# A change to a kernel

A Trainium2 kernel in raw Bass. Each change is traced through the code before it is run; then its result is given, and at the end why.

## The inputs

The reference program's inputs, by name, type and shape:

~~~text
x: float32 [6250, 256]
src: int32 [100000]
dst: int32 [100000]
edge_type_8: int32 [100000]
L0_gnn_W1: float32 [256, 128]
L0_gnn_b1: float32 [128]
L0_gnn_W2: float32 [128, 256]
L0_gnn_b2: float32 [256]
L0_ffn_router_w: float32 [8, 256]
L0_ffn_w1: float32 [8, 256, 256]
L0_ffn_b1: float32 [8, 256]
L0_ffn_w2: float32 [8, 256, 256]
L0_ffn_b2: float32 [8, 256]
L1_gnn_W: float32 [8, 256, 256]
L1_gnn_attn_src: float32 [8, 32]
L1_gnn_attn_dst: float32 [8, 32]
L1_ffn_Wr: float32 [256, 8]
L1_ffn_br: float32 [8]
L1_ffn_W1: float32 [8, 256, 512]
L1_ffn_b1: float32 [8, 512]
L1_ffn_W2: float32 [8, 512, 256]
L1_ffn_b2: float32 [8, 256]
L1_ffn_gamma: float32 [256]
L1_ffn_beta: float32 [256]
~~~

## The kernel

This version passes the check below. Parts that the changes do not touch are left out, as marked.

~~~python
from contextlib import ExitStack
import concourse.bass as bass
from concourse import mybir
ALU = mybir.AluOpType
ACT = mybir.ActivationFunctionType
F32 = mybir.dt.float32
BF16 = mybir.dt.bfloat16
F16 = mybir.dt.float16
I32 = mybir.dt.int32
AX = mybir.AxisListType.X
P = 128
NODES = 6250
D = 256
KD = D // P
HID = 128
EDGES = 100000
TYPES = 8
HEADS = 8
HD = D // HEADS
EXPERTS = 8
FF = 512
NT = -(-NODES // P)
NPAD = NT * P
ET = -(-EDGES // P)
STEPS = -(-(ET + NT - 1) // 16) * 16
ETP = ET + 2
SCH = -(-(STEPS + 8) // P)
PSTEPS = SCH * P
TURNS = STEPS // 16
HALVES = ETP // 8
RING = 32
PAD_DST = 1 << 20
ROW = D + HEADS
GT = 7
NG = NT // GT
GH = GT * P // 2
HW = HD + 1
SBS = 16
NSB = STEPS // SBS
RB = 3
LINK = P + 1
RS = NT + 1
SLOTS = (2 * NPAD + EXPERTS * (P - 1)) // P
S0 = RS * EXPERTS
# ... lines 45 to 48 left out
        self.sem = ctx.enter_context(nc.semaphore(name))
        self.base = 0
    def lift(self, engine):
        engine.sem_inc(self.sem, 1)
        self.base = 1
    def after(self, n):
        self.base += n
class Tally:
    def __init__(self, engine, counts, start=0):
        self.engine, self.sem, self.start, self.base, self.n = engine, counts.sem, start, counts.base, 0
    def up(self):
        self.n += 1
        return 1
    def value(self):
        return self.base + self.start + self.n
def load_registers(engine, name, row, start, count, top=None):
    regs = [engine.alloc_register(f"{name}_{engine.engine.name}_{q}") for q in range(count)]
    engine.load(regs, row[0:1, bass.ds(start, count)])
    return regs if top is None else [engine.snap(r, min_val=0, max_val=top) for r in regs]
# ... lines 68 to 87 left out
def gnn_ffn_kernel(nc, x, src, dst, typ, src_e, dst_first, dst_firsts, g_w1, g_b1, g_w2, g_b2, m_rw, m_w1, m_b1,
# ... lines 89 to 91 left out
    def sb(name, shape, dt=F32, where=ctx):
        return where.enter_context(nc.sbuf_tensor(name, shape, dt))
    def sig(name):
        return Count(ctx, nc, name)
    with ctx:
# ... lines 97 to 101 left out
        t_tok = nc.dram_tensor("t_tok", ((EXPERTS * (NT + 1) + 1) * P, D), F32, kind="Internal").ap()
        t_y = nc.dram_tensor("t_y", (SLOTS * P, D), F32, kind="Internal").ap()
# ... lines 104 to 108 left out
        big = sb("big", [P, NT * ROW])
# ... lines 110 to 117 left out
        iota = sb("iota", [P, P])
        ident = sb("ident", [P, P])
        iota8m = sb("iota8m", [P, 8])
        ones = sb("ones", [1, P])
        minus_p = sb("minus_p", [P, 1])
# ... lines 123 to 129 left out
        ps = [psum[:, b, :] for b in range(8)]
        s_in = sig("s_in")
        s_out = sig("s_out")
        s_pool = sig("s_pool")
        s_dve = sig("s_dve")
        s_act = sig("s_act")
        s_pe = sig("s_pe")
        s_row = [sig(f"s_row{j}") for j in range(RB * SBS)]
# ... lines 138 to 184 left out
        with ExitStack() as ph:
# ... lines 186 to 191 left out
            with ExitStack() as dg:
                GW = GT * P
                FT = -(-ETP // P)
# ... lines 195 to 197 left out
                spare = big[:, NT * HID:NT * ROW]
                xn = [spare[:, k * D:(k + 1) * D] for k in range(4)]
                xnt = [spare[:, (4 + k) * D:(5 + k) * D] for k in range(4)]
# ... lines 201 to 210 left out
                before = sb("before", [P, FT], F32, dg)
# ... lines 212 to 219 left out
                found = sb("found", [P, GT, P], BF16, dg)
# ... lines 221 to 223 left out
                shift = sb("shift", [P, NT], F32, dg)
# ... lines 225 to 228 left out
                upto = sb("upto", [P, NT, SCH], F32, dg)
# ... lines 230 to 232 left out
                s_iota, s_const, s_begun, s_tiles, s_count, s_tile_of, s_seen, s_var, s_std, s_shift = (
                    sig(f"s_i_{k}") for k in ("iota", "const", "begun", "tiles", "count", "tile_of", "seen", "var", "std", "shift"))
                s_xn, s_turned, s_even, s_mapped, s_left, s_found, s_before, s_root, s_scaled, s_raw, s_seg, s_table = (
                    sig(f"s_i_{k}") for k in ("xn", "turned", "even", "mapped", "left", "found", "before", "root", "scaled", "raw", "seg", "table"))
                s_level = sig("s_i_level")
                s_first, s_weights, s_line = (sig(f"s_i_{k}") for k in ("first", "weights", "line"))
                s_x = [sig(f"s_i_x{k}") for k in range(NG)]
                vector_steps = []
                with nc.Block() as b:
# ... lines 242 to 282 left out
                    def _(v):
# ... lines 284 to 305 left out
                        def begin(g):
# ... lines 307 to 311 left out
                        def count(g):
# ... lines 313 to 588 left out
            for conv in range(2):
                with nc.Block() as b, ExitStack() as cv:
# ... lines 591 to 623 left out
                    def _(t):
# ... lines 625 to 628 left out
                        with t.Fori(0, TURNS) as i:
                            for h in range(2):
                                slots = load_registers(t, f"r{conv}{h}", slot, i * 16 + 8 * h, 8, RING - 1)
                                last = t.value_load(fetch[0:1, bass.ds(i * 2 + h, 1)], min_val=0, max_val=HALVES - 1)
# ... lines 633 to 650 left out
                    def _(v):
# ... lines 652 to 662 left out
                        with v.Fori(0, TURNS) as i:
                            for h in range(2):
                                v.wait_ge(s_used.sem, s_used.base + i * 16 + 8 * h + 16)
                                build_hot(v, hot[1 - h][:], i * 16 + 8 * h + 8, ps[7][:, 0:P]).then_inc(s_hot.sem, 1)
                                tiles = load_registers(v, f"c{conv}h{h}", nrow, i * 16 + 8 * h, 8, NT - 1)
# ... lines 668 to 676 left out
                for j in range(RING):
                    s_row[j].after(16 * (HALVES // 4 + (j // 8 < HALVES % 4)))
            s_same.after(16 * (2 + HEADS))
            s_in.after(16)
        gcn_rows.close()
        with ExitStack() as mo:
            addr = sb("m_addr", [P, 2, NT], I32, mo)
            share = sb("m_share", [P, 2, NT], F32, mo)
            wt = big[:, 0:KD * TYPES * D].rearrange("p (k c) -> p k c", k=KD)
            b1r = big[:, NT * ROW - 2 * EXPERTS * D:NT * ROW - EXPERTS * D].rearrange("p (e f) -> p e f", e=EXPERTS)
            b2r = big[:, NT * ROW - EXPERTS * D:NT * ROW].rearrange("p (e f) -> p e f", e=EXPERTS)
            wa = sb("a_wa", [P, KD, 2 * TYPES * HEADS], F32, mo)
# ... lines 689 to 695 stand in the diff
                with ExitStack() as ph:
                    rw = sb("m_rws", [P, KD, EXPERTS], F32, ph)
                    b1c = sb("m_b1c", [P, EXPERTS * KD], F32, ph)
                    b1t = sb("m_b1t", [EXPERTS * KD, P], F32, ph)
                    upper = sb("m_upper", [P, P], F32, ph)
                    every = sb("m_every", [P, P], F32, ph)
                    start_of = sb("m_start", [P, EXPERTS], F32, ph)
                    EARLY, RK = 3, P
                    carry0 = sb("m_carry0", [P, EXPERTS * (GT + 1)], F32, ph)
                    zero = sb("m_zero", [P, D], F32, ph)
                    xa = [sb(f"m_xa{k}", [P, HID], F32, ph) for k in range(4)]
                    xat = [sb(f"m_xat{k}", [P, P], F32, ph) for k in range(4)]
                    xn = [sb(f"m_xn{k}", [P, GT, D], F32, ph) for k in range(3)]
                    xnt = [sb(f"m_xnt{k}", [P, D], F32, ph) for k in range(4)]
                    prob, one1, one2, tmp8, rank, mine = (sb(f"m_{k}", [P, GT, EXPERTS], F32, ph)
                                                          for k in ("prob", "one1", "one2", "tmp8", "rank", "mine"))
                    top1, top2, total = (sb(f"m_{k}", [P, GT], F32, ph) for k in ("top1", "top2", "total"))
                    taken = sb("m_taken", [P, EXPERTS, GT + 1], F32, ph)
# ... lines 714 to 732 stand in the diff
                            sp.dma_start(rw[:], m_rw.rearrange("(k p) e -> p k e", p=P)).then_inc(s_in.sem, 16)
                            sp.dma_start(b1c[:], m_b1.rearrange("p e k -> p (e k)")).then_inc(s_in.sem, 16)
                            sp.dma_start(w1[:], m_w1.rearrange("e (k p) f -> p e k f", p=P)).then_inc(s_out.sem, 16)
# ... lines 736 to 758 stand in the diff
                                    g_.wait_ge(s_sent.sem, s_sent.base + g - 1)
                                for j in range(GT):
                                    n = g * GT + j
                                    for k in range(2):
                                        q = g % 2 * 2 * GT + 2 * j + k
                                        g_.indirect_dma_start(out=t_tok, out_offset=bass.IndirectOffsetOnAxis(ap=addr[:, k, n:n + 1], axis=0),
                                                              in_=xn[g % 3][:, j, :], in_offset=None).then_inc(s_row[q].sem, 16)
                            g_.wait_ge(s_end.sem, s_end.base + 1)
                            for e in range(EXPERTS):
                                g_.indirect_dma_start(out=t_tok, out_offset=bass.IndirectOffsetOnAxis(ap=end[:, e:e + 1], axis=0),
                                                      in_=zero[:], in_offset=None).then_inc(s_row[4 * GT + e].sem, 16)
                        @b.scalar
                        def _(a):
# ... lines 772 to 788 left out
                            def flat(g):
# ... lines 790 to 809 left out
                        def _(t):
# ... lines 811 to 820 left out
                            def flip(n):
# ... lines 822 to 824 left out
                                for k in range(KD):
                                    m = t.transpose(ps[4 + n % 2][:, k * P:(k + 1) * P], xn[n // GT % 3][:, n % GT, k * P:(k + 1) * P], ident[:])
                                m.then_inc(s_flip.sem, 1)
                            def logits(n):
                                t.wait_ge(s_flat.sem, s_flat.base + n + 1)
                                if n % GT == 0 and n >= 2 * GT:
                                    t.wait_ge(s_took.sem, s_took.base + n // GT - 1)
                                    t.wait_ge(s_addr.sem, s_addr.base + n // GT - 1)
                                j = n % GT
                                for k in range(KD):
                                    m = t.matmul(ps[6 + n // GT % 2][:, j * EXPERTS:(j + 1) * EXPERTS], xnt[n % 4][:, k * P:(k + 1) * P], rw[:, k, :],
                                                 start=(k == 0), stop=(k == KD - 1))
                                m.then_inc(s_logit.sem, 1)
                            t.wait_ge(s_in.sem, s_in.base + 32)
                            t.transpose(ps[7][0:EXPERTS * KD, 0:P], b1c[:], ident[:]).then_inc(s_count.sem, 1)
# ... lines 840 to 846 stand in the diff
                                if j:
                                    project(j - 1)
                            for g in range(-1, NG):
# ... lines 850 to 862 left out
                                    rank(g)
                                if g + 2 < NG:
                                    for j in range(EARLY, GT):
# ... lines 866 to 873 stand in the diff
                            v.tensor_scalar(upper[:], iota[:], minus_p[:, 0:1], 0.0, ALU.add, ALU.is_ge).then_inc(s_const.sem, 1)
                            v.memset(every[:], 1.0).then_inc(s_const.sem, 1)
                            v.tensor_scalar(start_of[:], iota8m[:], 8.0, float(RS * P), ALU.add, ALU.mult).then_inc(s_const.sem, 1)
# ... lines 877 to 887 stand in the diff
                                    v.wait_ge(s_mapped.sem, s_mapped.base + n + 1)
                                    v.tensor_tensor(xs[:, n, :], xs[:, n, :], ps[2 + n % 2][:, 0:D], ALU.add).then_inc(s_summed.sem, 1)
                                if j:
                                    v.wait_ge(s_summed.sem, s_summed.base + n)
                                    v.bn_stats(bn6[:, n - 1, :], xs[:, n - 1, :]).then_inc(s_stat.sem, 1)
                            def variance(g):
# ... lines 894 to 898 left out
                                v.tensor_tensor(tmp_g, me, mo_, ALU.subtract).then_inc(c.sem, c.up())
# ... lines 900 to 923 left out
                            def route(g):
# ... lines 925 to 949 left out
                                v.tensor_tensor(taken[:, :, 0], upto[:, :, GT], upto[:, :, GT], ALU.max).then_inc(c.sem, c.up())
                                v.wait_ge(c.sem, c.value())
                                v.tensor_tensor_scan(upto[:].rearrange("p e j -> p (e j)"), carry0[:], taken[:].rearrange("p e j -> p (e j)"), 0.0,
                                                     ALU.mult, ALU.add).then_inc(s_sel.sem, 1)
# ... lines 954 to 960 left out
                                v.wait_ge(c.sem, c.value())
                                v.tensor_tensor(share[:, 0, w], top1[:], total[:], ALU.mult).then_inc(c.sem, c.up())
                                v.tensor_tensor(share[:, 1, w], top2[:], total[:], ALU.mult).then_inc(c.sem, c.up())
# ... lines 964 to 969 stand in the diff
                                for k, one in enumerate((one1, one2)):
                                    v.tensor_tensor(one[:], one[:], rank[:], ALU.mult).then_inc(c.sem, c.up())
                                    if more:
                                        first_part(g + 2, 5 + k)
                                    v.wait_ge(c.sem, c.value())
                                    v.tensor_reduce(addrf[:, k, w], one[:], AX, ALU.add).then_inc(c.sem, c.up())
                                v.wait_ge(c.sem, c.value())
                                v.tensor_copy(addr[:, :, w], addrf[:, :, w]).then_inc(s_addr.sem, 1)
# ... lines 978 to 983 left out
                            for g in range(-1, NG):
                                if g + 1 < NG:
                                    normalise(g + 1)
                                if g >= 0:
                                    route(g)
                                elif NG > 1:
# ... lines 990 to 1072 stand in the diff
                                if i == XB:
                                    for m, a in enumerate((a_src, a_dst)):
                                        sp.dma_start(attn[:, m, :], a.rearrange("h d o -> (h d o)").unsqueeze(0).to_broadcast([P, D])).then_inc(s_in.sem, 16)
                                if XB < i <= XB + PIECES:
                                    k, q = divmod(i - XB - 1, PIECES // KD)
# ... lines 1078 to 1085 stand in the diff
                        def _(t):
                            up_of = [t.alloc_register(f"m_up{j}") for j in range(8)]
                            down_of = [t.alloc_register(f"m_down{j}") for j in range(8)]
                            def turn(i):
                                t.wait_ge(s_xin[i % XB].sem, s_xin[i % XB].base + i // XB * 16 + 16)
                                if i >= 2:
                                    t.wait_ge(s_flat.sem, s_flat.base + i - 1)
                                for k in range(KD):
                                    m = t.transpose(ps[i % 2][:, k * P:(k + 1) * P], xin[i % XB][:, k * P:(k + 1) * P], ident[:])
                                m.then_inc(s_turned.sem, 1)
                            def up(i):
                                batch(t, up_of, 1, i)
                                t.wait_ge(s_flat.sem, s_flat.base + i + 1)
                                if i >= 2:
                                    t.wait_ge(s_biased.sem, s_biased.base + i - 1)
                                e = t.snap(up_of[i % 8], min_val=0, max_val=EXPERTS - 1)
                                for k in range(KD):
                                    m = t.matmul(ps[2 + i % 2][:, 0:D], xt[i % 3][:, k * P:(k + 1) * P], w1[:, e, k, :],
                                                 start=(k == 0), stop=(k == KD - 1))
                                m.then_inc(s_up.sem, 1)
                            def flip(i):
                                t.wait_ge(s_gelu.sem, s_gelu.base + i + 1)
                                if i >= 2:
                                    t.wait_ge(s_level.sem, s_level.base + i - 1)
                                for k in range(KD):
                                    m = t.transpose(ps[4 + i % 2][:, k * P:(k + 1) * P], hb[i % 3][:, k * P:(k + 1) * P], ident[:])
                                m.then_inc(s_flipped.sem, 1)
                            def down(i):
                                batch(t, down_of, 1, i)
                                t.wait_ge(s_level.sem, s_level.base + i + 1)
                                if i >= 2:
                                    t.wait_ge(s_y.sem, s_y.base + i - 1)
                                e = t.snap(down_of[i % 8], min_val=0, max_val=EXPERTS - 1)
                                for k in range(KD):
# ... lines 1120 to 1125 stand in the diff
                                if 1 <= i <= SLOTS:
                                    up(i - 1)
                                if 2 <= i <= SLOTS + 1:
                                    flip(i - 2)
                                if i >= 3:
                                    down(i - 3)
                        @b.scalar
                        def _(a):
                            for i in range(SLOTS + 2):
                                if i < SLOTS:
                                    a.wait_ge(s_turned.sem, s_turned.base + i + 1)
                                    if i >= 3:
                                        a.wait_ge(s_up.sem, s_up.base + i - 2)
                                    a.copy(xt[i % 3][:], ps[i % 2][:, 0:D]).then_inc(s_flat.sem, 1)
                                if 1 <= i <= SLOTS:
                                    a.wait_ge(s_biased.sem, s_biased.base + i)
                                    a.activation(hb[(i - 1) % 3][:], hb[(i - 1) % 3][:], ACT.Gelu).then_inc(s_gelu.sem, 1)
                                if i >= 2:
                                    a.wait_ge(s_flipped.sem, s_flipped.base + i - 1)
                                    if i >= 5:
                                        a.wait_ge(s_down.sem, s_down.base + i - 4)
# ... lines 1147 to 1153 stand in the diff
                                batch(v, up_of, 1, i)
                                v.wait_ge(s_up.sem, s_up.base + i + 1)
                                if i >= 3:
                                    v.wait_ge(s_flipped.sem, s_flipped.base + i - 2)
                                e = v.snap(up_of[i % 8], min_val=0, max_val=EXPERTS - 1)
                                v.tensor_tensor(hb[i % 3][:], b1r[:, e, :], ps[2 + i % 2][:, 0:D], ALU.add).then_inc(s_biased.sem, 1)
                            def leave(i):
                                batch(v, down_of, 1, i)
                                v.wait_ge(s_down.sem, s_down.base + i + 1)
                                if i >= YB:
                                    v.wait_ge(s_left_y[i % YB].sem, s_left_y[i % YB].base + i // YB * 16)
                                e = v.snap(down_of[i % 8], min_val=0, max_val=EXPERTS - 1)
# ... lines 1166 to 1172 stand in the diff
                                v.wait_ge(c.sem, c.value())
                                v.tensor_tensor(weighed[:].rearrange("p (r o) -> p r o", r=rs), wt[:, k, w * PIECE:(w + 1) * PIECE].rearrange("p (r o) -> p r o", r=rs),
                                                attn[:, m, :].unsqueeze(1).to_broadcast([P, rs, D]), ALU.mult).then_inc(c.sem, c.up())
                                v.wait_ge(c.sem, c.value())
                                at = m * TYPES * HEADS + w * rs * HEADS
                                v.tensor_reduce(wa[:, k, at:at + rs * HEADS], weighed[:].rearrange("p (q d) -> p q d", d=HD), AX, ALU.add).then_inc(c.sem, c.up())
                            def link(q):
                                if q == 0:
                                    v.memset(joined[:, 0:1], 0.0).then_inc(s_links.sem, 1)
                                    v.tensor_tensor(joined[:, 1:PSTEPS], onward[:, 1:PSTEPS], through[:, 0:PSTEPS - 1], ALU.is_equal).then_inc(s_links.sem, 1)
                                if q == 1:
                                    v.wait_ge(s_links.sem, s_links.base + 2)
                                    v.tensor_tensor(onward[:], onward[:], through[:], ALU.is_equal).then_inc(s_links.sem, 1)
                                if q == 2:
                                    v.wait_ge(s_links.sem, s_links.base + 3)
                                    v.tensor_tensor(through[:], onward[:], joined[:], ALU.mult).then_inc(s_links.sem, 1)
                                if q == 3:
                                    v.wait_ge(s_links.sem, s_links.base + 4)
                                    v.tensor_tensor(onward[:, 0:PSTEPS - 1], onward[:, 0:PSTEPS - 1], joined[:, 1:PSTEPS], ALU.mult).then_inc(s_links.sem, 1)
                                if q == 4:
                                    v.wait_ge(s_links.sem, s_links.base + 5)
                                    v.memset(onward[:].rearrange("a (b j) -> a b j", j=SBS)[:, :, SBS - 1:SBS], 0.0).then_inc(s_links.sem, 1)
                            def readdress(e):
                                v.wait_ge(c.sem, c.value())
# ... lines 1197 to 1202 stand in the diff
                                if i >= 3:
                                    leave(i - 3)
                                if 8 <= i < 13:
                                    link(i - 8)
                                if 14 <= i < 14 + EXPERTS:
                                    readdress(i - 14)
                                if i == 14 + EXPERTS:
                                    v.wait_ge(c.sem, c.value())
                                    v.tensor_copy(addr[:], addrf[:]).then_inc(c.sem, c.up())
                                if 30 <= i < 30 + 2 * PIECES:
# ... lines 1213 to 1221 stand in the diff
            with ExitStack() as ph:
                back = [sb(f"a_back{k}", [P, D], F32, ph) for k in range(CB)]
                stats = sb("a_stats", [P, NT, 6], F32, ph)
                mv = sb("a_mv", [P, NT, 2], F32, ph)
                eps = sb("a_eps", [P, 1], F32, ph)
                xn = [sb(f"a_xn{k}", [P, D], F32, ph) for k in range(3)]
                xnt = [sb(f"a_xnt{k}", [P, D], F32, ph) for k in range(2)]
                rows = [sb(f"a_rows{k}", [P, TYPES, HEADS, HW], F32, ph) for k in range(2)]
                s_comb, s_eps, s_seen, s_spread, s_inv, s_norm = (sig(f"s_p_{k}") for k in ("comb", "eps", "seen", "spread", "inv", "norm"))
                s_turned, s_flat, s_wide, s_left, s_right, s_attn = (
                    sig(f"s_p_{k}") for k in ("turned", "flat", "wide", "left", "right", "attn"))
                with nc.Block() as b:
# ... lines 1234 to 1357 left out
            with ExitStack() as ph:
# ... lines 1359 to 1392 left out
                s_links = [sig(f"s_links{k}") for k in range(3)]
# ... lines 1394 to 1421 left out
                with nc.Block() as b:
# ... lines 1423 to 1433 left out
                    def _(sp):
                        def links(n):
# ... lines 1436 to 1459 left out
                    def _(a):
                        def upright(q):
                            n, h = divmod(q, 2)
                            flat = hott[h][:].rearrange("p s e -> p (s e)")
# ... lines 1464 to 1724 left out
        with ExitStack() as l1:
            recip = sb("a_recip", [P, NT, HEADS], F32, l1)
            with nc.Block() as b:
                @b.vector
                def _(v):
                    c = Tally(v, s_dve)
                    every = acc[:].rearrange("p n (h c) -> p n h c", h=HEADS)
# ... lines 1732 to 1757 left out
        with ExitStack() as ph:
# ... lines 1759 to 1770 left out
            load = sb("f_load", [1, 1, EXPERTS], F32, ph)
# ... lines 1772 to 1777 left out
            xn = [sb(f"f_xn{k}", [P, D], F32, ph) for k in range(2)]
# ... lines 1779 to 1813 left out
            vector_steps = []
# ... lines 1815 to 1996 left out
def kernel(x, src, dst, edge_type_8, L0_gnn_W1, L0_gnn_b1, L0_gnn_W2, L0_gnn_b2, L0_ffn_router_w,
# ... lines 1998 to 2002 left out
    def tiles(a, fill):
        a = np.asarray(a)
        full = np.full((ETP * P,), fill, a.dtype)
# ... lines 2006 to 2035 left out
    for name, a in arrays.items():
        a = np.ascontiguousarray(a)
        feeds[f"in_{name}"] = a
        args.append(nc.dram_tensor(f"in_{name}", a.shape, mybir.dt.from_np(a.dtype), kind="ExternalInput").ap())
# ... lines 2040 to 2043 left out
~~~

## The check

Each version is built for the chip and then run in the instruction-level simulator with its race detector on. The run must end, and the outputs must be finite and agree with the reference within bounds. A version can fail by a data race, a semaphore race, a deadlock, NaN or inf, wrong values, a read of memory that it has not written, or a refusal by the build. The simulator fills memory that was never written with NaN and refuses most reads of bytes that still belong to an earlier tile. The race detector takes semaphore waits and drains, with what follows from them, as order. Queue order serves between TensorE's matmuls and transposes, except in the row-tile case below; on another engine it does not order a compute instruction's write after an earlier compute instruction's read, whatever the distance. It also counts as data races, when nothing orders them, two engines on one PSUM bank and 32-partition quadrant, reads included; two matmuls from different row tiles of one tiling mode into one bank and quadrant; and two Pool instructions in which different Q7 cores both read or both write the same 16 partitions, the cores being counted from each operand's start partition. A wait on an engine's compute instruction covers its earlier compute instructions. Most reads of SBUF or PSUM bytes last written under another tensor's name are refused, padding included.

## Change 1, to the kernel above

~~~diff
--- before.py
+++ after.py
@@ -689,7 +689,7 @@
             with ExitStack() as ex:
                 w1 = sb("m_w1s", [P, EXPERTS, KD, D], F32, ex)
                 w2 = sb("m_w2s", [P, EXPERTS, KD, D], F32, ex)
-                where = sb("m_where", [1, 2, SLOTS], I32, ex)
+                where = sb("m_where", [1, 3, SLOTS], I32, ex)
                 choice = sb("m_choice", [P, 2, NT], F32, ex)
                 addrf = sb("m_addrf", [P, 2, NT], F32, ex)
                 shift = sb("m_shift", [P, EXPERTS], F32, ex)
@@ -714,19 +714,48 @@
                     upto = sb("m_upto", [P, EXPERTS, GT + 1], F32, ph)
                     endf = sb("m_endf", [P, EXPERTS], F32, ph)
                     end = sb("m_end", [P, EXPERTS], I32, ph)
-                    tiles_i = sb("m_tilesi", [P, EXPERTS], I32, ph)
-                    tiles_f = sb("m_tilesf", [P, EXPERTS], F32, ph)
                     ends = sb("m_ends", [P, EXPERTS], F32, ph)
-                    nth_i = sb("m_nthi", [1, SLOTS], I32, ph)
-                    nth = sb("m_nth", [1, SLOTS], F32, ph)
-                    full = sb("m_full", [1, SLOTS, EXPERTS], F32, ph)
-                    whose = sb("m_whose", [1, SLOTS], F32, ph)
-                    begun = sb("m_begun", [1, SLOTS], F32, ph)
+                    LV = NG + 1
+                    count = sb("m_count", [P, LV, EXPERTS], F32, ph)
+                    count_i = sb("m_counti", [P, LV, EXPERTS], I32, ph)
+                    upto_tile = sb("m_uptotile", [P, LV + 1, EXPERTS], F32, ph)
+                    tiles, last, begin, value = (sb(f"m_{k}", [P, LV, EXPERTS], F32, ph) for k in ("tiles", "last", "begin", "value"))
+                    inside, before, each = (sb(f"m_{k}", [P, LV, EXPERTS], F32, ph) for k in ("inside", "before", "each"))
+                    expert_of = sb("m_expert", [P, EXPERTS], F32, ph)
+                    spot = sb("m_spot", [P, 2], F32, ph)
+                    found = sb("m_found", [P, 3], F32, ph)
                     s_evened, s_summed, s_sqrt, s_norm = s_even, s_left, s_std, s_xn
                     s_flip, s_flat, s_logit, s_took, s_exp = s_begun, s_tiles, s_seen, s_found, s_seg
-                    s_sel, s_rank, s_addr, s_sent, s_end, s_nth = s_table, s_raw, s_tile_of, s_shift, s_before, s_level
+                    s_sel, s_rank, s_addr, s_sent, s_end, s_where = s_table, s_raw, s_tile_of, s_shift, s_before, s_level
                     s_stat = s_root
                     vector_steps = []
+                    XB, YB, PIECE = 6, 4, 512
+                    FULL = 2 * NT - EXPERTS + 1
+                    spare = big[:, NT * HID:NT * ROW - 2 * EXPERTS * D]
+                    xin = [sb(f"m_xin{k}", [P, D], F32, ph) for k in range(XB)]
+                    xt = xnt[0:3]
+                    hb = [spare[:, k * D:(k + 1) * D] for k in range(3)]
+                    ht = [xn[(NG - 3) % 3][:, k, :] for k in range(3)]
+                    yb = [xn[(NG - 3) % 3][:, 3 + k, :] for k in range(YB)]
+                    attn = spare[:, 3 * D:5 * D].rearrange("p (m f) -> p m f", m=2)
+                    moved = spare[:, 7 * D:7 * D + 2 * NT].rearrange("p (k n) -> p k n", k=2)
+                    weighed = spare[:, 5 * D:5 * D + PIECE]
+                    s_xin = s_x[0:XB]
+                    s_left_y = [sig(f"s_x_left{k}") for k in range(YB)]
+                    tok_tiles = t_tok.rearrange("(t p) f -> t p f", p=P)
+                    y_tiles = t_y.rearrange("(t p) f -> t p f", p=P)
+                    STORE = XB + 4
+                    PIECES = KD * TYPES * D // PIECE
+                    def batch(engine, regs, table, i):
+                        if i % 8 == 0:
+                            engine.load(regs[0:min(8, SLOTS - i)], where[0:1, table, i:min(i + 8, SLOTS)])
+                    def landed(engine, g):
+                        for j in range(2 * GT):
+                            k = g % 2 * 2 * GT + j
+                            engine.wait_ge(s_row[k].sem, s_row[k].base + g // 2 * 16 + 16)
+                    def zeroed(engine):
+                        for e in range(EXPERTS):
+                            engine.wait_ge(s_row[4 * GT + e].sem, s_row[4 * GT + e].base + 16)
                     with nc.Block() as b:
                         @b.sync
                         def _(sp):
@@ -736,23 +765,16 @@
                             sp.dma_start(w2[:], m_w2.rearrange("e (k p) f -> p e k f", p=P)).then_inc(s_out.sem, 16)
                             sp.dma_start(b2r.rearrange("p e f -> p (e f)"),
                                          m_b2.rearrange("e f -> (e f)").unsqueeze(0).to_broadcast([P, EXPERTS * D])).then_inc(s_out.sem, 16)
-                            sp.wait_ge(s_const.sem, s_const.base + 8)
+                            sp.wait_ge(s_const.sem, s_const.base + 12)
                             sp.dma_start(t_b1.rearrange("a (q p) -> (a q) p", p=P), b1t[:]).then_inc(s_out.sem, 16)
                             sp.dma_start(t_tok[S0 * P:(S0 + 1) * P, :], zero[:]).then_inc(s_out.sem, 16)
                             sp.wait_ge(s_out.sem, s_out.base + 16 * 5)
                             sp.dma_start(b1r.rearrange("p e f -> p (e f)"), t_b1.to_broadcast([P, EXPERTS * D])).then_inc(s_out.sem, 16)
-                            for g in range(NG):
-                                for j in range(2 * GT):
-                                    k = g % 2 * 2 * GT + j
-                                    sp.wait_ge(s_row[k].sem, s_row[k].base + g // 2 * 16 + 16)
+                            for g in range(NG - 2):
+                                landed(sp, g)
                                 sp.sem_inc(s_sent.sem, 1)
-                            for e in range(EXPERTS):
-                                sp.wait_ge(s_row[4 * GT + e].sem, s_row[4 * GT + e].base + 16)
-                            sp.wait_ge(s_out.sem, s_out.base + 16 * 6)
                         @b.gpsimd
                         def _(g_):
-                            g_.iota(nth_i[:], [[1, SLOTS]], base=0, channel_multiplier=0).then_inc(s_nth.sem, 1)
-                            g_.wait_ge(s_nth.sem, s_nth.base + 1)
                             for g in range(NG):
                                 g_.wait_ge(s_addr.sem, s_addr.base + g + 1)
                                 if g >= 2:
@@ -840,7 +862,8 @@
                             def rank(g):
                                 t.wait_ge(s_sel.sem, s_sel.base + g + 1)
                                 t.matmul(ps[7][:, RK:RK + GT * EXPERTS], upper[:], taken[:, :, 1:GT + 1], start=True, stop=False)
-                                t.matmul(ps[7][:, RK:RK + GT * EXPERTS], every[:], upto[:, :, 0:GT], start=False, stop=True).then_inc(s_rank.sem, 1)
+                                t.matmul(ps[7][:, RK:RK + GT * EXPERTS], every[:], upto[:, :, 0:GT], start=False, stop=True)
+                                t.matmul(ps[7][:, RK + GT * EXPERTS:RK + (GT + 1) * EXPERTS], every[:], upto[:, :, GT], start=True, stop=True).then_inc(s_rank.sem, 1)
                             for j in range(GT + 1):
                                 if j < GT:
                                     turn(j)
@@ -866,8 +889,10 @@
                                         if j + 1 < GT:
                                             turn(n + j + 1)
                                         project(n + j)
-                            t.wait_ge(s_addr.sem, s_addr.base + NG)
-                            t.matmul(ps[7][:, 0:EXPERTS], every[:], upto[:, :, GT], start=True, stop=True).then_inc(s_count.sem, 1)
+                            t.wait_ge(s_where.sem, s_where.base + 1)
+                            for k in range(3):
+                                m = t.matmul(ps[6][0:1, k * P:(k + 1) * P], found[:, k:k + 1], ident[:], start=True, stop=True)
+                            m.then_inc(s_count.sem, 1)
                         @b.vector
                         def _(v):
                             c = Tally(v, s_dve)
@@ -877,11 +902,15 @@
                             v.memset(carry0[:], 1.0).then_inc(s_const.sem, 1)
                             v.memset(zero[:], 0.0).then_inc(s_const.sem, 1)
                             v.memset(upto[:], 0.0).then_inc(s_const.sem, 1)
-                            v.wait_ge(s_const.sem, s_const.base + 6)
+                            v.memset(upto_tile[:], 0.0).then_inc(s_const.sem, 1)
+                            v.tensor_scalar(expert_of[:], iota8m[:], 8.0, None, ALU.add).then_inc(s_const.sem, 1)
+                            v.tensor_scalar(spot[:, 0:1], minus_p[:], -1.0, -1.0, ALU.mult, ALU.add).then_inc(s_const.sem, 1)
+                            v.tensor_scalar(spot[:, 1:2], minus_p[:], -1.0, -1.0 - S0, ALU.mult, ALU.add).then_inc(s_const.sem, 1)
+                            v.wait_ge(s_const.sem, s_const.base + 10)
                             v.memset(carry0[:].rearrange("p (e j) -> p e j", e=EXPERTS)[:, :, 0:1], 0.0).then_inc(s_const.sem, 1)
                             v.wait_ge(s_count.sem, s_count.base + 1)
                             v.tensor_copy(b1t[:], ps[7][0:EXPERTS * KD, 0:P]).then_inc(s_const.sem, 1)
-                            v.wait_ge(s_const.sem, s_const.base + 8)
+                            v.wait_ge(s_const.sem, s_const.base + 12)
                             def first_part(g, j):
                                 n = g * GT + j
                                 if j < GT:
@@ -964,6 +993,7 @@
                                 v.wait_ge(s_rank.sem, s_rank.base + g + 1)
                                 v.tensor_tensor(rank[:], ps[7][:, RK:RK + GT * EXPERTS].rearrange("p (e j) -> p j e", e=EXPERTS),
                                                 start_of[:].unsqueeze(1).to_broadcast(wide), ALU.add).then_inc(c.sem, c.up())
+                                v.tensor_copy(count[:, g, :], ps[7][:, RK + GT * EXPERTS:RK + (GT + 1) * EXPERTS]).then_inc(c.sem, c.up())
                                 v.wait_ge(c.sem, c.value())
                                 if more:
                                     first_part(g + 2, 4)
@@ -990,83 +1020,68 @@
                                     for j in range(GT + 1):
                                         first_part(1, j)
                                     variance(1)
+                            v.tensor_tensor(endf[:], count[:, NG - 1, :], start_of[:], ALU.add).then_inc(c.sem, c.up())
+                            v.tensor_scalar(count[:, NG, :], count[:, NG - 1, :], float(P - 1), None, ALU.add).then_inc(c.sem, c.up())
+                            v.wait_ge(c.sem, c.value())
+                            v.tensor_scalar(endf[:], endf[:], minus_p[:, 0:1], -1.0, ALU.subtract, ALU.add).then_inc(c.sem, c.up())
+                            v.tensor_copy(count_i[:], count[:]).then_inc(c.sem, c.up())
+                            v.wait_ge(c.sem, c.value())
+                            v.tensor_copy(end[:], endf[:]).then_inc(s_end.sem, 1)
+                            v.tensor_scalar(count_i[:], count_i[:], 7, None, ALU.arith_shift_right).then_inc(c.sem, c.up())
+                            v.wait_ge(c.sem, c.value())
+                            v.tensor_copy(upto_tile[:, 1:LV + 1, :], count_i[:]).then_inc(c.sem, c.up())
+                            v.wait_ge(c.sem, c.value())
+                            v.tensor_tensor(tiles[:], upto_tile[:, 1:LV + 1, :], upto_tile[:, 0:LV, :], ALU.subtract).then_inc(c.sem, c.up())
+                            v.tensor_tensor_scan(ends[:], every[:, 0:EXPERTS], upto_tile[:, LV, :], 0.0, ALU.mult, ALU.add).then_inc(c.sem, c.up())
+                            v.wait_ge(c.sem, c.value())
+                            v.tensor_tensor_scan(last[:].rearrange("p l e -> p (l e)"), every[:, 0:LV * EXPERTS],
+                                                 tiles[:].rearrange("p l e -> p (l e)"), 0.0, ALU.mult, ALU.add).then_inc(c.sem, c.up())
+                            v.tensor_tensor(shift[:], ends[:], upto_tile[:, LV, :], ALU.subtract).then_inc(c.sem, c.up())
+                            v.wait_ge(c.sem, c.value())
+                            v.tensor_tensor(begin[:], last[:], tiles[:], ALU.subtract).then_inc(c.sem, c.up())
+                            v.scalar_tensor_tensor(shift[:], shift[:], float(P), start_of[:], ALU.mult, ALU.subtract).then_inc(c.sem, c.up())
+                            v.tensor_scalar(before[:], last[:], spot[:, 0:1], None, ALU.is_le).then_inc(c.sem, c.up())
+                            v.wait_ge(c.sem, c.value())
+                            v.tensor_tensor(value[:], upto_tile[:, 0:LV, :], begin[:], ALU.subtract).then_inc(c.sem, c.up())
+                            v.scalar_tensor_tensor(inside[:], begin[:], spot[:, 0:1], before[:], ALU.is_le, ALU.subtract).then_inc(c.sem, c.up())
+                            v.wait_ge(c.sem, c.value())
+                            v.scalar_tensor_tensor(value[:], expert_of[:].unsqueeze(1).to_broadcast([P, LV, EXPERTS]), float(RS), value[:],
+                                                   ALU.mult, ALU.add).then_inc(c.sem, c.up())
+                            v.tensor_tensor(each[:], inside[:], expert_of[:].unsqueeze(1).to_broadcast([P, LV, EXPERTS]), ALU.mult).then_inc(c.sem, c.up())
+                            v.wait_ge(c.sem, c.value())
+                            v.tensor_reduce(found[:, 1:2], each[:].rearrange("p l e -> p (l e)"), AX, ALU.add).then_inc(c.sem, c.up())
+                            v.scalar_tensor_tensor(before[:], value[:], spot[:, 1:2], inside[:], ALU.add, ALU.mult).then_inc(c.sem, c.up())
+                            v.scalar_tensor_tensor(value[:], shift[:].unsqueeze(1).to_broadcast([P, LV, EXPERTS]), 1.0 / P, value[:],
+                                                   ALU.mult, ALU.add).then_inc(c.sem, c.up())
+                            v.wait_ge(c.sem, c.value())
+                            v.tensor_reduce(found[:, 0:1], before[:].rearrange("p l e -> p (l e)"), AX, ALU.add).then_inc(c.sem, c.up())
+                            v.tensor_tensor(value[:], value[:], inside[:], ALU.mult).then_inc(c.sem, c.up())
+                            v.wait_ge(c.sem, c.value())
+                            v.tensor_scalar(found[:, 0:1], found[:, 0:1], float(S0), None, ALU.add).then_inc(c.sem, c.up())
+                            v.tensor_reduce(found[:, 2:3], value[:].rearrange("p l e -> p (l e)"), AX, ALU.add).then_inc(c.sem, c.up())
+                            v.wait_ge(c.sem, c.value())
+                            v.tensor_tensor(found[:, 2:3], found[:, 2:3], spot[:, 0:1], ALU.add).then_inc(s_where.sem, 1)
                             v.wait_ge(s_count.sem, s_count.base + 2)
-                            counts = ps[7][:, 0:EXPERTS]
-                            v.tensor_tensor(endf[:], counts, start_of[:], ALU.add).then_inc(c.sem, c.up())
-                            v.tensor_copy(tiles_i[:], counts).then_inc(c.sem, c.up())
-                            v.wait_ge(c.sem, c.value())
-                            v.tensor_scalar(endf[:], endf[:], minus_p[:, 0:1], -1.0, ALU.subtract, ALU.add).then_inc(c.sem, c.up())
-                            v.tensor_scalar(tiles_i[:], tiles_i[:], P - 1, None, ALU.add).then_inc(c.sem, c.up())
-                            v.wait_ge(c.sem, c.value())
-                            v.tensor_copy(end[:], endf[:]).then_inc(s_end.sem, 1)
-                            v.tensor_scalar(tiles_i[:], tiles_i[:], 7, None, ALU.arith_shift_right).then_inc(c.sem, c.up())
-                            v.wait_ge(c.sem, c.value())
-                            v.tensor_copy(tiles_f[:], tiles_i[:]).then_inc(c.sem, c.up())
-                            v.wait_ge(s_nth.sem, s_nth.base + 1)
-                            v.tensor_copy(nth[:], nth_i[:]).then_inc(c.sem, c.up())
-                            v.wait_ge(c.sem, c.value())
-                            v.tensor_tensor_scan(ends[:], every[:, 0:EXPERTS], tiles_f[:], 0.0, ALU.mult, ALU.add).then_inc(c.sem, c.up())
-                            v.wait_ge(c.sem, c.value())
-                            all_slots = [1, SLOTS, EXPERTS]
-                            v.tensor_tensor(shift[:], ends[:], tiles_f[:], ALU.subtract).then_inc(c.sem, c.up())
-                            v.tensor_tensor(full[:], ends[0:1, :].unsqueeze(1).to_broadcast(all_slots), nth[:].unsqueeze(2).to_broadcast(all_slots),
-                                            ALU.is_le).then_inc(c.sem, c.up())
-                            v.wait_ge(c.sem, c.value())
-                            v.tensor_reduce(whose[:], full[:], AX, ALU.add).then_inc(c.sem, c.up())
-                            v.wait_ge(c.sem, c.value())
-                            v.scalar_tensor_tensor(shift[:], shift[:], float(P), start_of[:], ALU.mult, ALU.subtract).then_inc(c.sem, c.up())
-                            v.tensor_tensor(full[:], full[:], ends[0:1, :].unsqueeze(1).to_broadcast(all_slots), ALU.mult).then_inc(c.sem, c.up())
-                            v.wait_ge(c.sem, c.value())
-                            v.tensor_reduce(begun[:], full[:], AX, ALU.max).then_inc(c.sem, c.up())
-                            v.wait_ge(c.sem, c.value())
-                            v.tensor_tensor(begun[:], nth[:], begun[:], ALU.subtract).then_inc(c.sem, c.up())
-                            v.wait_ge(c.sem, c.value())
-                            v.scalar_tensor_tensor(begun[:], whose[:], float(RS), begun[:], ALU.mult, ALU.add).then_inc(c.sem, c.up())
-                            v.wait_ge(c.sem, c.value())
-                            v.tensor_scalar(whose[:], whose[:], float(EXPERTS - 1), None, ALU.min).then_inc(c.sem, c.up())
-                            v.tensor_scalar(nth[:], begun[:], float(S0), None, ALU.min).then_inc(c.sem, c.up())
-                            v.wait_ge(c.sem, c.value())
-                            v.tensor_copy(where[:, 0, :], nth[:]).then_inc(c.sem, c.up())
-                            v.tensor_copy(where[:, 1, :], whose[:]).then_inc(c.sem, c.up())
-                            v.wait_ge(c.sem, c.value())
+                            v.tensor_copy(where[:], ps[6][0:1, 0:3 * P].rearrange("a (k q) -> a k q", k=3)[:, :, 0:SLOTS]).then_inc(s_where.sem, 1)
+                            v.wait_ge(s_where.sem, s_where.base + 2)
                             vector_steps.append(c.n)
-                    s_dve.after(vector_steps[0])
-                    s_in.after(32)
-                    s_out.after(16 * 6)
-                    for k in range(4 * GT):
-                        s_row[k].after(16 * ((NG + 1 - k // (2 * GT)) // 2))
-                    for e in range(EXPERTS):
-                        s_row[4 * GT + e].after(16)
-                XB, YB, PIECE = 6, 4, 512
-                with ExitStack() as ph:
-                    xin = [sb(f"m_xin{k}", [P, D], F32, ph) for k in range(XB)]
-                    xt = [sb(f"m_xt{k}", [P, D], F32, ph) for k in range(3)]
-                    hb = [sb(f"m_hb{k}", [P, D], F32, ph) for k in range(3)]
-                    ht = [sb(f"m_ht{k}", [P, D], F32, ph) for k in range(3)]
-                    yb = [sb(f"m_yb{k}", [P, D], F32, ph) for k in range(YB)]
-                    attn = sb("m_attn", [P, 2, D], F32, ph)
-                    moved = sb("m_moved", [P, 2, NT], F32, ph)
-                    weighed = sb("m_weighed", [P, PIECE], F32, ph)
-                    s_turned, s_flat, s_up, s_biased, s_gelu, s_flipped, s_level, s_down, s_y, s_links = (
-                        sig(f"s_x_{k}") for k in ("turned", "flat", "up", "biased", "gelu", "flipped", "level", "down", "y", "links"))
-                    s_xin = s_x[0:XB]
-                    s_left_y = [sig(f"s_x_left{k}") for k in range(YB)]
-                    tok_tiles = t_tok.rearrange("(t p) f -> t p f", p=P)
-                    y_tiles = t_y.rearrange("(t p) f -> t p f", p=P)
-                    STORE = XB + 4
-                    PIECES = KD * TYPES * D // PIECE
-                    vector_steps = []
-                    def batch(engine, regs, table, i):
-                        if i % 8 == 0:
-                            engine.load(regs[0:min(8, SLOTS - i)], where[0:1, table, i:min(i + 8, SLOTS)])
-                    with nc.Block() as b:
+                        s_turned, s_flat, s_up, s_biased, s_gelu, s_flipped, s_level, s_down, s_y, s_links = (
+                            sig(f"s_x_{k}") for k in ("turned", "flat", "up", "biased", "gelu", "flipped", "level", "down", "y", "links"))
                         @b.sync
                         def _(sp):
                             from_of = [sp.alloc_register(f"m_from{j}") for j in range(8)]
                             wide = a_wt.rearrange("(k p) r o -> p k (r o)", p=P)
+                            to_of = [sp.alloc_register(f"m_to{j}") for j in range(8)]
+                            sp.wait_ge(s_where.sem, s_where.base + 2)
                             for i in range(SLOTS + STORE):
                                 if i < SLOTS:
                                     batch(sp, from_of, 0, i)
+                                    if i == FULL - 2 * 2 * GT:
+                                        landed(sp, NG - 2)
+                                    if i == FULL - 2 * GT:
+                                        landed(sp, NG - 1)
+                                    if i == FULL:
+                                        zeroed(sp)
                                     if i >= XB:
                                         sp.wait_ge(s_turned.sem, s_turned.base + i - XB + 1)
                                     sp.dma_start(xin[i % XB][:], tok_tiles[sp.snap(from_of[i % 8], min_val=0, max_val=S0)]).then_inc(s_xin[i % XB].sem, 16)
@@ -1078,8 +1093,9 @@
                                     sp.dma_start(wt[:, k, q * PIECE:(q + 1) * PIECE], wide[:, k, q * PIECE:(q + 1) * PIECE]).then_inc(s_in.sem, 16)
                                 if i >= STORE:
                                     n = i - STORE
+                                    batch(sp, to_of, 2, n)
                                     sp.wait_ge(s_y.sem, s_y.base + n + 1)
-                                    sp.dma_start(y_tiles[n], yb[n % YB][:]).then_inc(s_left_y[n % YB].sem, 16)
+                                    sp.dma_start(y_tiles[sp.snap(to_of[n % 8], min_val=0, max_val=SLOTS - 1)], yb[n % YB][:]).then_inc(s_left_y[n % YB].sem, 16)
                             for k in range(YB):
                                 sp.wait_ge(s_left_y[k].sem, s_left_y[k].base + 16 * ((SLOTS - k + YB - 1) // YB))
                         @b.tensor
@@ -1120,6 +1136,8 @@
                                     m = t.matmul(ps[6 + i % 2][:, 0:D], ht[i % 3][:, k * P:(k + 1) * P], w2[:, e, k, :],
                                                  start=(k == 0), stop=(k == KD - 1))
                                 m.then_inc(s_down.sem, 1)
+                            t.wait_ge(s_where.sem, s_where.base + 2)
+                            t.wait_ge(s_out.sem, s_out.base + 16 * 6)
                             for i in range(SLOTS + 3):
                                 if i < SLOTS:
                                     turn(i)
@@ -1147,7 +1165,7 @@
                                     a.copy(ht[(i - 2) % 3][:], ps[4 + i % 2][:, 0:D]).then_inc(s_level.sem, 1)
                         @b.vector
                         def _(v):
-                            c = Tally(v, s_dve)
+                            c = Tally(v, s_dve, vector_steps[0])
                             up_of = [v.alloc_register(f"m_dup{j}") for j in range(8)]
                             down_of = [v.alloc_register(f"m_ddown{j}") for j in range(8)]
                             def bias(i):
@@ -1166,7 +1184,7 @@
                                 v.tensor_tensor(yb[i % YB][:], b2r[:, e, :], ps[6 + i % 2][:, 0:D], ALU.add).then_inc(s_y.sem, 1)
                             def scores(q):
                                 if q == 0:
-                                    v.wait_ge(s_in.sem, s_in.base + 16 * (2 + PIECES))
+                                    v.wait_ge(s_in.sem, s_in.base + 32 + 16 * (2 + PIECES))
                                 m, part = divmod(q, PIECES)
                                 k, w = divmod(part, PIECES // KD)
                                 rs = PIECE // D
@@ -1197,6 +1215,7 @@
                                 v.tensor_scalar(moved[:], choice[:], float(e - EXPERTS), shift[:, e:e + 1], ALU.is_equal, ALU.mult).then_inc(c.sem, c.up())
                                 v.wait_ge(c.sem, c.value())
                                 v.tensor_tensor(addrf[:], addrf[:], moved[:], ALU.add).then_inc(c.sem, c.up())
+                            v.wait_ge(s_out.sem, s_out.base + 16 * 6)
                             for i in range(SLOTS + 3):
                                 if 1 <= i <= SLOTS:
                                     bias(i - 1)
@@ -1213,9 +1232,14 @@
                                     scores(i - 30)
                             v.wait_ge(s_links.sem, s_links.base + 6)
                             v.wait_ge(c.sem, c.value())
-                            vector_steps.append(c.n)
-                    s_dve.after(vector_steps[0])
-                    s_in.after(16 * (2 + PIECES))
+                            vector_steps.append(vector_steps[0] + c.n)
+                    s_dve.after(vector_steps[1])
+                    s_in.after(32 + 16 * (2 + PIECES))
+                    s_out.after(16 * 6)
+                    for k in range(4 * GT):
+                        s_row[k].after(16 * ((NG + 1 - k // (2 * GT)) // 2))
+                    for e in range(EXPERTS):
+                        s_row[4 * GT + e].after(16)
             sdst = sb("sdst", [P, NT, TYPES * HEADS], F32, mo)
             QB = TYPES * D // 512
             CB = 4 * GT
~~~

### Trace

1. Hunks in order.
 - `where` grows to `[1, 3, SLOTS]`.
 - The first phase gets `count`, `upto_tile`, `value`, `spot`, `found` and others. The second phase's buffers other than `xin` move in as aliases: `xt` on `xnt`, `ht`/`yb` on `xn[(NG-3)%3]`, and `hb`, `attn`, `weighed`, `moved` on `spare` of `big`.
 - SP waits only for groups 0 to NG-3 and the Pool iota is gone.
 - PE `rank` gets a third matmul in `ps[7]`, and a tail matmul moves `found` to `ps[6]`.
 - DVE adds four `s_const` increments, a per-group count copy, and a new slot computation.
 - The two blocks become one. SP has staged waits at `FULL-28`, `FULL-14` and `FULL`. Stores go to a dynamic `y_tiles` index.
 - PE and DVE wait on `s_where` and `s_out`. The `s_dve` tally continues, and the `after` calls move to the end.

2. Constants: NT = 49, GT = 7, NG = 7, LV = 8, RS = 50, S0 = 400, SLOTS = 13560 // 128 = 105, FULL = 98 - 8 + 1 = 91.

3. Is `s_const` consistent? There are six old increments before the first wait plus four new, so 10. The `carry0` column gives 11 and `b1t` gives 12. The waits are 10, 12 and 12. This closes.

4. Does Pool still get its `s_sent`? For g = 6 it waits for `s_sent.base + 5`, and SP increments in `range(NG - 2)`, five times. `landed(6)` waits 3*16+16 = 64 on rows 0..13 (groups 0, 2, 4, 6), and `landed(5)` waits 48 on rows 14..27. The counts are reachable.

5. Can a slot read a token tile before it is full? After groups 0..g there are 14(g+1) tiles of rows over eight experts, so the sum of floors is at least 14(g+1) - 7. Groups 0..4 give 63 full tiles, 0..5 give 77, all give 91. SP waits for group 5 at i = 63, group 6 at i = 77, and padding at i = 91. The bound fits exactly, as long as the order is by level.

6. Is the order by level? `upper` needs strict order, so `minus_p` is -(p+1), which agrees with `endf - minus_p - 1`. Then `spot[:,0]` = p and `spot[:,1]` = p - 400. `inside` is (begin <= p) - (last <= p). `value` becomes e*50 + upto - begin; adding p - 400, masking, summing and adding 400 gives the source tile, and 400 for unused slots. The destination is value + shift/128 + p, which is the expert's first slot plus its tile number; unused slots keep p. The arithmetic holds.

7. PE hunks. The third `rank` matmul writes `ps[7]` columns 184..191 with its own start after the accumulation has stopped, so cleared bits harm nothing: per the Trainium skill's PSUM page, `first_mm` clears bits and not data. The DVE copy of those columns sits before the `c` wait that leads to `s_addr`, so whatever guards the `rank` read guards it too. The tail writes three [1,128] rows to `ps[6]`. DVE reads them after `s_count` 2, and PE continues only after `s_where` 2. This closes.

8. Now the new DVE sequence, looking at neighbours. One group between two waits reads:
 `v.scalar_tensor_tensor(before[:], value[:], spot[:, 1:2], inside[:], ALU.add, ALU.mult)`
 `v.scalar_tensor_tensor(value[:], shift[:]..., 1.0 / P, value[:], ALU.mult, ALU.add)`
 The first reads all 64 columns of `value`; the second writes the same 64 columns. Is there a wait between them? The next `v.wait_ge(c.sem, c.value())` stands after the second. The increment on the first is met by nobody before the second writes. Under the check, queue order on an engine other than TensorE does not order a write after an earlier read. This is an unordered pair on the same bytes, present on every schedule.

9. Are the neighbours the same? `before` is written in step three after a wait covering its read by `inside`. `count_i` is shifted in place after the wait on its copy. `shift` is rewritten after a wait. `found[:, 0:1]` is changed after the wait on its reduce. `value * inside` comes after a wait. Only the pair in step 8 is open. The printed `link(q)` steps wait before overwriting `onward` or `through`, so such a wait is needed in this code.

10. Aliases. `spare` spans columns 6272..8840 of `big`, 2568 columns. `moved` ends at 1792 + 98 = 1890, so it fits below `b1r`. `ht` and `yb` lie in `xn[1]`, last sent by group 4. ACT and DVE reach them only after PE turned a tile loaded by SP, which had run `landed(4)`. `xt` on `xnt` is written after `s_turned` from PE. These close. The other contents of `big` depend partly on lines left out.

11. Which waits went with the removed block end? Formerly SP waited for all scatters before DVE entered the second block. Now Pool's scatters of groups 5 and 6 use `ap=addr[:, k, n:n + 1]` and may still be pending. DVE rewrites `addr` at i = 14 + 8 = 22: `v.tensor_copy(addr[:], addrf[:])`, guarded only by `c.sem` and by the slot pipeline near slot 21. SP's `landed(sp, NG - 2)` comes only at i = 63 and `NG - 1` at i = 77. No wait that DVE has passed covers Pool's reads of columns 35..48 of `addr`. This is a second data race, Pool's offset reads against the DVE write.

12. Semaphore reuse: `s_in` goes from 32 to 32 + 160, and DVE waits for 192. The DVE tally starts at `vector_steps[0]`, which needs the first body to have run at registration. Whether `Block` runs bodies at once is not printed; nothing shown contradicts it. `s_flat` and `s_turned` are rebound between bodies, with the same dependence.

13. Space: `xin` adds 6 KiB and the new small tensors about 2.5 KiB, against roughly 5 KiB removed. The total cannot be formed with lines left out. The operands are legal: Pool touches no PSUM, fp32 matmuls write fp32, and the PSUM read into int32 SBUF is a DVE copy.

14. Weighing: the `value` pair of step 8 is certain and comes first, before the expert loop. The `addr` race of step 11 follows. Values would probably be right in order of issue, so the race detector is the expected first reporter. A refusal for space stays a small chance.

Verdict before the run: it fails with a data race (chance of passing: 4 in 100).

### Result

The version failed with a data race.

~~~text
RaceCondition: Single-core race (core 0)
WRITE(m_addr) without proper synchronization with prior op READ(m_addr) that updates s_row14 to 848, but this WRITE only waited on s_row14 >= 832.
Prior Instruction I-11813 :  PL DMACopy out=[dt.float32@t_tok_set:[[256, 51328], [1, 256]]] in=[dt.float32@m_xn2_set:[[1792, 128], [1, 256]], dt.int32@m_addr_set+35:[[98, 128], [1, 1]], R[Pool_last_index_11811]] queue=qPoolDynamic mode=Copy oob_is_err=True cce_op=AluOpType.bypass single_packet=False ant_dge_precooked=False  update:S[s_row14]+=16
Current Instruction I-21748 : DVE TensorCopy wait:S[s_dve]>=452 out=[dt.int32@m_addr_set:[[98, 128], [1, 98]]] in=[dt.float32@m_addrf_set:[[98, 128], [1, 98]]]  update:S[s_dve]++1
~~~

## Trying a fix

Step 11 found it. I-11813 is the Pool scatter of group 5 (column 35, `s_row14`); DVE's I-21748 rewrites `addr` having seen only group 3's 832, not 848. DVE needs both last groups' completions. Step 8's `value` pair, not reported, gets a wait too.

~~~diff
--- before.py
+++ after.py
@@ -1052,4 +1052,5 @@
                             v.tensor_reduce(found[:, 1:2], each[:].rearrange("p l e -> p (l e)"), AX, ALU.add).then_inc(c.sem, c.up())
                             v.scalar_tensor_tensor(before[:], value[:], spot[:, 1:2], inside[:], ALU.add, ALU.mult).then_inc(c.sem, c.up())
+                            v.wait_ge(c.sem, c.value())
                             v.scalar_tensor_tensor(value[:], shift[:].unsqueeze(1).to_broadcast([P, LV, EXPERTS]), 1.0 / P, value[:],
                                                    ALU.mult, ALU.add).then_inc(c.sem, c.up())
@@ -1228,4 +1229,6 @@
                                 if i == 14 + EXPERTS:
                                     v.wait_ge(c.sem, c.value())
+                                    landed(v, NG - 2)
+                                    landed(v, NG - 1)
                                     v.tensor_copy(addr[:], addrf[:]).then_inc(c.sem, c.up())
                                 if 30 <= i < 30 + 2 * PIECES:
~~~

`landed` waits for 48 on rows 14 to 27 and 64 on rows 0 to 13, so every scatter that reads `addr` has completed before the rewrite. Pool needs only `s_addr` and five `s_sent` increments, all given before SP's slot loop, so no deadlock follows. The tally is unchanged and no space is added. The remaining risk is a later race hidden so far, in the aliases or in lines left out. Chance of passing: 82 in 100.

The patched version passed the check.

The pass confirms that the `addr` race is gone; the patched version was not run on a chip. The two `landed` calls cure it. They place the wait early: at trip 22 DVE waits for groups 5 and 6, though SP needs them only at slots 63 and 77; the copy could stand at a later trip. The failing run passed the `value` pair unreported, so its added wait is not proven necessary.

## Why change 1 failed

The deciding rule, from the Trainium skill's DMA page, is that a DMA's completion semaphore is the order an author has. In the kernel before the change, SP waited for all groups before the first block ended, and the copy stood in the next block.

On a chip nothing keeps a late group 5 or 6 scatter from taking rewritten offsets and sending rows elsewhere. This was not run.

The trace in hindsight. Step 11 decided it, but was ranked second.

Step 8's pair, "present on every schedule", was not reported. The two `value` instructions have no wait between them, yet the failing run went past them to I-21748 without a report. The stated queue rule reads otherwise; why the check did not object is not shown. The patched version puts a wait there, so its pass says nothing about the pair. Step 9's "so such a wait is needed in this code" does not follow: the waits in `link(q)` show only that the author placed them.

Step 14 is false: "The `value` pair of step 8 is certain and comes first". The `addr` pair was the one reported.

The build doubts of steps 12 and 13 are settled: both versions built and ran. Step 10 rested partly on left-out lines, and the run of the patched version raises no objection to the aliases.

To carry over. When two blocks are merged and a wait for all indirect DMAs is split into later stages, check every later write not only to the data they move but to the offset tile they read, against the stage at which its engine inherits their completion.
